# A change to a kernel

A Trainium2 kernel in raw Bass. Each change is traced through the code before it is run; then its result is given, and at the end why.

## The inputs

From the reference program:

~~~python
kernel_name = 'mk_xattn_seq_d4_seqx_r8_4c3444'
~~~

The reference program's inputs, by name, type and shape:

~~~text
x: float32 [8, 128, 256]
ctx_2048: float32 [8, 128, 256]
mask_BxS2_ik0: int32 [8, 128]
mask_BxS2_bf1: bool [8, 128]
mask_Bx1x2048_bf1: bool [8, 1, 256]
L0_xattn_Wqkv0: float32 [3072, 128]
L0_xattn_Wqkv1: float32 [3072, 128]
L0_xattn_Winj0: float32 [3072, 128]
L0_xattn_Winj1: float32 [3072, 128]
L0_xattn_Wo: float32 [128, 1024]
L0_xattn_bo: float32 [128]
L0_xattn_r_w_bias: float32 [16, 64]
L1_xattn_q_w: float32 [256, 256]
L1_xattn_q_b: float32 [256]
L1_xattn_kv_w: float32 [256, 512]
L1_xattn_kv_b: float32 [512]
L1_xattn_out_w: float32 [256, 256]
L1_xattn_out_b: float32 [256]
L1_xattn_postnorm_w: float32 [256]
L1_xattn_mlp_w1: float32 [256, 1024]
L1_xattn_mlp_b1: float32 [1024]
L1_xattn_mlp_w2: float32 [1024, 256]
L1_xattn_mlp_b2: float32 [256]
L2_xattn_ln1_w: float32 [256]
L2_xattn_ln1_b: float32 [256]
L2_xattn_q_w: float32 [256, 256]
L2_xattn_q_b: float32 [256]
L2_xattn_k_w: float32 [256, 256]
L2_xattn_k_b: float32 [256]
L2_xattn_v_w: float32 [256, 256]
L2_xattn_v_b: float32 [256]
L2_xattn_cproj_w: float32 [256, 256]
L2_xattn_cproj_b: float32 [256]
L2_xattn_ln2_w: float32 [256]
L2_xattn_ln2_b: float32 [256]
L2_xattn_fc_w: float32 [256, 1024]
L2_xattn_fc_b: float32 [1024]
L2_xattn_proj_w: float32 [1024, 256]
L2_xattn_proj_b: float32 [256]
L3_xattn_Wq: float32 [128, 128]
L3_xattn_bq: float32 [128]
L3_xattn_Wk: float32 [128, 128]
L3_xattn_bk: float32 [128]
L3_xattn_Wv: float32 [128, 128]
L3_xattn_bv: float32 [128]
~~~

## The kernel

This version passes the check below. Parts that the changes do not touch are left out, as marked.

~~~python
from contextlib import ExitStack
import concourse.bass as bass
from concourse import mybir
from concourse.alu_op_type import AluOpType as ALU
F32 = mybir.dt.float32
BF16 = mybir.dt.bfloat16
I32 = mybir.dt.int32
U8 = mybir.dt.uint8
ACT = mybir.ActivationFunctionType
AX_X = mybir.AxisListType.X
P = 128
B = 8
D = 256
NH = 16
HG = 4
NG = NH // HG
# ... lines 17 to 24 left out
NCOLS = sum(n for _, n in COLS.values())
# ... lines 26 to 30 left out
STEPS = {0: 4, 1: 2, 2: 1, 3: 4}
SC_BASE = {0: 0, 1: 16, 2: 24, 3: 28}
SC_N = 44
# ... lines 34 to 45 left out
PROJ = [f"qp{i}" for i in range(4)] + [f"kp{i}" for i in range(4)] + [f"vp{i}" for i in range(4)]
# ... lines 47 to 57 left out
def build(nc, z_in, ctxT_in, ctx_in, mask1, mask2, mask3, w0, wo, w1qk, w1v, w1o, w1a, w1b,
          w2qkv, w2o, w2a, w2b, w3, cols_in, rows_in, ident_in, hmask_in, sel_in, out):
    with ExitStack() as stack:
# ... lines 61 to 64 left out
        def sem(name):
            return stack.enter_context(nc.semaphore(name))
        MX = [ps(f"MX{i}") for i in range(2)]
        SC = [ps(f"SC{i}") for i in range(2)]
        PV = [ps(f"PV{i}") for i in range(2)]
        GP = [ps(f"GP{i}") for i in range(2)]
        W0 = sb("W0", [P, 6, 4, 512])
        WO = sb("WO", [P, 8, P])
# ... lines 73 to 77 left out
        WA = sb("WA", [P, 2, 1024])
        WB = sb("WB", [P, 8, D])
        W3 = sb("W3", [P, 3, P])
        cols = sb("cols", [P, NCOLS])
# ... lines 82 to 84 left out
        hmask = sb("hmask", [P, 8 + 16])
# ... lines 86 to 92 left out
        Q12 = work[:, 0:NH * P].rearrange("p (h l) -> p h l", l=P)
        Q3 = work[:].rearrange("p (h l) -> p h l", l=D)
        X, T, G = (work[:, 1024 * i:1024 * i + 1024] for i in range(3))
# ... lines 96 to 100 left out
        Q0 = sb("Q0", [P, NH, D])
        K0 = sb("K0", [P, 8, D])
        K0b = sb("K0b", [P, 2, 2, D], BF16)
        Qb = sb("Qb", [P, 2, HG, D], BF16)
        V0 = sb("V0", [P, 2, 1024])
# ... lines 106 to 109 left out
        nmT = sb("nmT", [P, 2, D], BF16)
        U3 = sb("U3", [P, NG, D])
        x0, lat, junk, rec = (U3[:, i, :] for i in range(4))
        K1 = sb("K1", [P, 2, D])
        K1b = sb("K1b", [P, 2, D], BF16)
        V1 = sb("V1", [P, 2, NH, 32])
        K2 = sb("K2", [P, 2, P])
        K2b = sb("K2b", [P, 2, P], BF16)
        V2 = sb("V2", [P, NH, 32])
        K3 = sb("K3", [P, D])
        K3b = sb("K3b", [P, D], BF16)
        V3 = V1
# ... lines 122 to 146 left out
        xn = xm
        stat3 = sb("stat3", [P, 4])
        C3 = sb("C3", [P, 4, D])
        scratch = nc.dram_tensor("scratch", [P, NG, D], F32, kind="Internal").ap()
        def col(name, i=0):
            return cols[:, COLS[name][0] + i:COLS[name][0] + i + 1]
        def colrange(name, a, b):
            return cols[:, COLS[name][0] + a:COLS[name][0] + b]
# ... lines 155 to 162 stand in the diff
        gp_full = [sem(f"gp_full{i}") for i in range(2)]
        sc_full, pv_done, den_done = sem("sc_full"), sem("pv_done"), sem("den_done")
        mx_done, s_hi, nm_ready, nmT_ready, p_ready, ps_ready = (
            sem(n) for n in ("mx_done", "s_hi", "nm_ready", "nmT_ready", "p_ready", "ps_ready"))
        (s_Q0, s_Qb, s_K0, s_V0, s_A0, s_x0, s_x0T, s_var0, s_pow0, s_latT, s_lat, s_hT, s_Qx, s_K1, s_K1b, s_V1, s_K2,
         s_K2b, s_V2, s_K3, s_K3b, s_v3, s_V3, s_Ax, s_U3) = (sem("s_" + n) for n in (
             "Q0", "Qb", "K0", "V0", "A0", "x0", "x0T", "var0", "pow0", "latT", "lat", "hT", "Qx", "K1", "K1b", "V1", "K2",
             "K2b", "V2", "K3", "K3b", "v3", "V3", "Ax", "U3"))
        (s_res1, s_res2, s_xa, s_ssq, s_var, s_pow, s_xb, s_oT, s_X, s_sq, s_T, s_th, s_G, s_x1, s_x3) = (
            sem("s_" + n) for n in ("res1", "res2", "xa", "ssq", "var", "pow", "xb", "oT", "X", "sq", "T", "th",
                                    "G", "x1", "x3"))
        (s_msk, s_xm, s_nst, s_ninv, s_xn, s_v, s_std, s_o3) = (
            sem("s_" + n) for n in ("msk", "xm", "nst", "ninv", "xn", "v", "std", "o3"))
        v_step, p_step, f_step, v_apart, p_apart = (
            sem(n) for n in ("v_step", "p_step", "f_step", "v_apart", "p_apart"))
# ... lines 178 to 181 left out
        class Order:
            def __init__(self, names, base, b):
                self.names, self.base, self.b = names, base, b
            def at(self, name):
                n = self.names.index(name)
                return n % 2, self.base + n // 2
            def bank_taken(self, name):
# ... lines 189 to 191 left out
                if n < 0:
                    name, k = (PROJ[n], 0) if is_first(self.b) else (BODY[n], self.b - 1)
# ... lines 194 to 203 left out
        prologue = Order(PROJ, 0, None)
# ... lines 205 to 223 left out
        class Apart:
# ... lines 225 to 228 left out
            def wait(self, *waits):
# ... lines 230 to 232 left out
                self.eng.tensor_tensor(self.scratch, half[:], half[:], ALU.add).then_inc(self.s, 1)
# ... lines 234 to 252 left out
        def unit_heads(L, g, u):
# ... lines 254 to 256 left out
            return list(range(HG * g, HG * g + HG)), u if L == 1 else 0, P
        def order_of_maxima(L):
            steps = STEPS[L]
# ... lines 260 to 263 left out
            for _, g, u in (unit for unit in MX_UNITS if unit[0] == L):
                at = g * steps - 1 if u == "T" else g * steps + u - steps - 1
                before[max(at, -1)].append((g, u))
            return before
        EARLY = {11: 2, 12: 2, 13: 1, 14: 1}
        def early_maxima(n):
# ... lines 270 to 272 left out
            at = sum(count for m, count in EARLY.items() if m < n)
            return units[at:at + EARLY.get(n, 0)]
# ... lines 275 to 279 left out
        assert len(BODY) % 2 == len(LAST) % 2 == 0
        block = stack.enter_context(nc.Block())
        @block.sync
        def _(sp):
            def load_mlp(a, c):
                sp.dma_start(WA[:], a).then_inc(ld_mlp, 16)
                sp.dma_start(WB[:], c).then_inc(ld_mlp, 16)
            sp.dma_start(zP[:], z_in[0]).then_inc(ld_proj, 16)
            sp.dma_start(uP[:], ctx_in[0]).then_inc(ld_proj, 16)
# ... lines 289 to 295 stand in the diff
            sp.dma_start(WO[:], wo).then_inc(ld_wo, 16)
            sp.dma_start(rows[:], rows_in.to_broadcast([P, NROWS])).then_inc(ld_rows, 16)
            for dst, src in ((W1QK, w1qk), (W1V, w1v), (W1O, w1o)):
                sp.dma_start(dst[:], src).then_inc(ld_w1, 16)
            load_mlp(w1a, w1b)
            for dst, src in ((W2QKV, w2qkv), (W2O, w2o)):
                sp.dma_start(dst[:], src).then_inc(ld_w2, 16)
            sp.dma_start(W3[:], w3).then_inc(ld_w3, 16)
            def store_batch(b):
                sp.wait_ge(s_o3, b + 1)
                sp.dma_start(out[b], C3[:, 3, :]).then_inc(st_out, 16)
            def body(b):
                wait(sp, s_V3, b)
                sp.dma_start(hT[:, :, 0:P], ctxT_in[b]).then_inc(ld_ctx, 16)
                sp.dma_start(uC[:], ctx_in[b]).then_inc(ld_ctx, 16)
                wait(sp, s_x0, b)
                sp.dma_start(zR[:], z_in[b]).then_inc(ld_res, 16)
                wait(sp, s_msk, N_MSK * b)
                sp.dma_start(m1row[0:1, :], mask1[b]).then_inc(ld_msk, 16)
                sp.dma_start(m1col[:], mask1[b].rearrange("o p -> p o")).then_inc(ld_msk, 16)
                sp.dma_start(m2row[0:1, :], mask2[b]).then_inc(ld_msk, 16)
                sp.dma_start(m2col[:], mask2[b].rearrange("o p -> p o")).then_inc(ld_msk, 16)
                sp.dma_start(m3row[:], mask3[b].to_broadcast([P, D])).then_inc(ld_msk, 16)
                for c in range(2):
                    sp.dma_start(m3col[:, c:c + 1], mask3[b][:, c * P:c * P + P].rearrange("o p -> p o"))\
                        .then_inc(ld_msk, 16)
                if not is_last(b):
                    for s in (s_Q0, s_K0, s_V0):
                        sp.wait_ge(s, 4 * b + 4)
                    sp.dma_start(zP[:], z_in[b + 1]).then_inc(ld_proj, 16)
                    sp.dma_start(uP[:], ctx_in[b + 1]).then_inc(ld_proj, 16)
                if not is_first(b):
                    store_batch(b - 1)
                sp.wait_ge(s_x1, b + 1)
                load_mlp(w2a, w2b)
                if not is_last(b):
                    sp.wait_ge(s_x3, b + 1)
                    load_mlp(w1a, w1b)
                sp.wait_ge(s_U3, 2 * b + 2)
                sp.dma_start(scratch, U3[:]).then_inc(st_u3, 16)
                sp.wait_ge(st_u3, 16 * b + 16)
                for q in range(3):
                    for g in range(NG):
                        src = scratch.rearrange("(s r) g i -> g s r i", r=32)[g][:, 8 * q:8 * q + 8, :]
                        sp.dma_start(C3[32 * g:32 * g + 32, q, :], src).then_inc(ld_c3, 16)
            every_batch(sp, body)
            store_batch(B - 1)
            sp.wait_ge(st_out, 16 * B)
        @block.tensor
        def _(pe):
            def project(name, o, k):
                bank, n = o.at(name)
                i = int(name[-1])
                if name in ("qp0", "kp0"):
                    pe.wait_ge(ld_proj, 32 * k + 32)
                if n >= 1 if isinstance(n, int) else True:
                    pe.wait_ge(*o.bank_taken(name))
                if name[0] in "qk":
                    for c in range(2):
                        piece, at = divmod((2 * i + c + (8 if name[0] == "k" else 0)) * P, 512)
                        pe.wait_ge(ld_w0[piece], 16)
                        for s in range(2):
                            dst = GP[bank][:, c * D + s * P:c * D + s * P + P]
                            pe.matmul(dst, W0[:, piece, 2 * s, at:at + P], zP[:, s * P:s * P + P],
                                      start=True, stop=False)
                            mm = pe.matmul(dst, W0[:, piece, 2 * s + 1, at:at + P], uP[:, s * P:s * P + P],
                                           start=False, stop=True)
                else:
                    s, w = divmod(i, 2)
                    pe.wait_ge(ld_w0[4 + w], 16)
                    pe.matmul(GP[bank][:], zP[:, s * P:s * P + P], W0[:, 4 + w, 2 * s, :], start=True, stop=False)
                    mm = pe.matmul(GP[bank][:], uP[:, s * P:s * P + P], W0[:, 4 + w, 2 * s + 1, :],
                                   start=False, stop=True)
                mm.then_inc(gp_full[bank], 1)
            def maxima_pass(b, L, Kb, mrow, ready):
                steps = STEPS[L]
                halves = 2 if L in (0, 3) else 1
                def ready_group(g):
                    pe.wait_ge(s_Qb, 16 * b + 4 * L + g + 1)
# ... lines 375 to 379 left out
                def maxima(g, u):
                    n = MX_UNITS.index((L, g, u))
                    dst = MX[n % 2]
                    wait(pe, *mx_bank_taken(b, n))
                    if mrow is not None:
                        keys = mrow.shape[1]
                        pe.matmul(dst[:].rearrange("p (a k) -> p a k", k=keys), sel[:, HG, :],
                                  mrow.unsqueeze(1).to_broadcast([P, 512 // keys, keys]), start=True, stop=False,
                                  skip_group_check=True)
                    if L in (0, 3):
                        parts = [(HG * g + u, s) for s in range(2)]
                    else:
                        per = HG // steps
                        parts = [(HG * g + per * u + j, 0) for j in range(per)]
                    w = 512 // len(parts)
                    for j, (h, s) in enumerate(parts):
                        mm = pe.matmul(dst[:, j * w:j * w + w], Qb[:, g % 2, h % HG, s * P:s * P + P], Kb(h),
                                       start=mrow is None, stop=True, skip_group_check=True)
                    mm.then_inc(mx_full[n % 2], 1)
                def shift_rows(g):
# ... lines 400 to 403 left out
                    if L == 2:
                        mm = pe.transpose(rows_out[0:16, 0:P], nm[:, g // 2].rearrange("p s k -> p (s k)"), identb[:])
                    else:
                        for s in range(halves):
                            mm = pe.transpose(rows_out[0:8, s * P:s * P + P], nm[:, g % 2, s, :], identb[:])
                    mm.then_inc(mx_full[n % 2], 1)
                def make(g, u):
# ... lines 411 to 416 left out
                return make
            def attention(b, o, L, make, K, Qf, V, v_ready, between=None, beside=None, amid=None):
                steps = STEPS[L]
                def scores(g, u):
                    n = SC_BASE[L] + g * steps + u
                    heads, kc, w = unit_heads(L, g, u)
                    wait(pe, p_ready, SC_N * b + n - 1)
                    if u == 0:
                        pe.wait_ge(nmT_ready, shifts(b, L, g))
                    for j, h in enumerate(heads):
# ... lines 427 to 435 stand in the diff
                    m = PV_BASE[L] + {0: 2 * g + u // 2, 3: g // 2}.get(L, g)
                    pe.wait_ge(p_ready, SC_N * b + n + 1)
                    if (kc == 0 if L == 0 else u == 0 and (L < 3 or g % 2 == 0)):
                        wait(pe, *pv_bank_taken(b, m))
                    at = w * (g % 2) if L == 3 else 0
                    for j, h in enumerate(heads):
                        if L == 0:
                            dst, v = PV[m % 2][64 * j:64 * j + 64, 0:D], V[:, kc, h * 64:h * 64 + 64]
                        else:
                            s = 32 * (h % HG)
                            dst, v = PV[m % 2][s:s + 32, at:at + w], V(h, kc)
                        mm = pe.matmul(dst, v, Pr[:, n % 4, j * w:j * w + w], start=(kc == 0),
                                       stop=(kc == 1 or L == 2), skip_group_check=True)
                    mm.then_inc(pv_done, 1)
                def denominator(c):
                    pe.wait_ge(ps_ready, 8 * b + c + 1)
                    for j in range(2):
                        mm = pe.matmul(PV[c % 2][64 * j:64 * j + 64, D:2 * D], ones[:],
                                       Psum[:, c % 2, j * D:j * D + D], start=True, stop=True,
                                       skip_group_check=True)
                    mm.then_inc(den_done, 1)
                def out_chunk(c):
                    bank, n = o.at("wo")
                    if c == 0:
                        pe.wait_ge(*o.bank_taken("wo"))
                        pe.wait_ge(ld_wo, 16)
                    pe.wait_ge(s_A0, 8 * b + c + 1)
                    mm = pe.matmul(GP[bank][:, 0:D], WO[:, c, :], A0[:, c, :], start=(c == 0), stop=(c == 7),
                                   skip_group_check=True)
                    if c == 7:
                        mm.then_inc(gp_full[bank], 1)
# ... lines 467 to 494 left out
            def maxima0(b):
                return maxima_pass(b, 0, lambda h: K0b[:, h // HG % 2, h // 2 % 2, :], None, [])
            def body(b):
# ... lines 498 to 508 left out
                def transpose_pair(name, src, ready):
                    g, full = begin(name, ready)
                    for c in range(2):
                        mm = pe.transpose(g[:, c * P:c * P + P], src[:, c * P:c * P + P], ident[:])
                    mm.then_inc(full, 1)
                def heads_T(name, W, rhs, width, *ready):
                    g, full = begin(name, *ready)
                    for m in range(2):
                        for c in range(2):
                            mm = pe.matmul(g[:, m * width:m * width + width], W[:, c, m * P:m * P + P], rhs(c),
                                           start=(c == 0), stop=(c == 1), skip_group_check=True)
                    mm.then_inc(full, 1)
                def slots_out(name, W, which):
                    g, full = begin(name)
                    for s in range(NG):
                        pe.wait_ge(s_Ax, 8 * b + 4 * which + s + 1)
                        mm = pe.matmul(g[:, 0:D], Ax[:, s, :], W[:, s, :], start=(s == 0), stop=(s == NG - 1))
                    mm.then_inc(full, 1)
                def mlp_in(name, *ready):
                    g, full = begin(name, *ready)
                    for j in range(4):
                        f = 4 * int(name[1]) + j
                        for c in range(2):
                            mm = pe.matmul(g[:, j * P:j * P + P], WA[:, c, f * P:f * P + P], oT[:, c, :],
                                           start=(c == 0), stop=(c == 1), skip_group_check=True)
                    mm.then_inc(full, 1)
                def mlp_out(name, which):
                    g, full = begin(name)
                    for f in range(8):
                        if f % 4 == 0:
# ... lines 539 to 545 stand in the diff
                for c in range(2):
                    mm = pe.transpose(PV[0][:, c * P:c * P + P], x0[:, c * P:c * P + P], ident[:])
                mm.then_inc(s_x0T, 1)
                fill("kp1", "kp2")
                heads_T("q1", W1QK[:, 0], lambda c: hT[:, c, P:D], P, (s_hT, b + 1), (ld_w1, 48))
                heads_T("k1", W1QK[:, 1], lambda c: hT[:, c, :], D, (ld_ctx, 32 * b + 32))
                def v1(name, kc):
                    g, full = begin(name)
                    for c in range(2):
                        mm = pe.matmul(g[:, 0:D], hT[:, c, kc * P:kc * P + P], W1V[:, c, :],
                                       start=(c == 0), stop=(c == 1))
                    mm.then_inc(full, 1)
                v1("v1", 1)
                def amid1():
                    wait(pe, *pv_bank_taken(b, 9))
                    for c in range(2):
                        mm = pe.transpose(PV[1][:, c * P:c * P + P], hT[:, c, P:D], ident[:])
                    mm.then_inc(s_latT, 1)
                    v1("v1c", 0)
# ... lines 565 to 571 stand in the diff
                transpose_pair("oT", xb, (s_xb, 3 * b + 1))
                fill("vp0")
                mlp_in("m0", (s_oT, 3 * b + 1), (ld_mlp, 64 * b + 32))
                mlp_in("m1")
                heads_T("k2", W2QKV[:, 1], lambda c: hT[:, c, 0:P], P, (ld_w2, 32))
                fill("vp1")
                mlp_out("w2", 0)
                fill("qp2")
                g, full = begin("v2")
                for c in range(2):
                    mm = pe.matmul(g[:, 0:D], hT[:, c, 0:P], W2QKV[:, 2, c, :], start=(c == 0), stop=(c == 1))
                mm.then_inc(full, 1)
                transpose_pair("yT", xb, (s_xb, 3 * b + 2))
                fill("vp2")
# ... lines 586 to 592 stand in the diff
                pe.matmul(g[:, 0:D], W3[:, 1, :], uC[:], start=True, stop=True).then_inc(full, 1)
                transpose_pair("yT2", xb, (s_xb, 3 * b + 3))
                g, full = begin("v3")
                for kc in range(2):
                    mm = pe.matmul(g[:, kc * P:kc * P + P], uC[:, kc * P:kc * P + P], W3[:, 2, :],
                                   start=True, stop=True, skip_group_check=True)
                mm.then_inc(full, 1)
                mlp_in("n0", (s_oT, 3 * b + 3), (ld_mlp, 64 * b + 64))
                mlp_in("n1")
                fill("vp3")
                mlp_out("w4", 1)
                g, full = begin("q3", (s_x3, b + 1))
                pe.matmul(g[:, 0:D], W3[:, 0, :], x3[:], start=True, stop=True).then_inc(full, 1)
                make = maxima_pass(b, 3, lambda h: K3b[:], b3row[:], [(s_K3b, b + 1)])
                make0 = None if is_last(b) else maxima0(b + 1)
                def beside(n):
# ... lines 609 to 621 stand in the diff
        @block.scalar
        def _(act):
            def take(o, name):
                bank, n = o.at(name)
                act.wait_ge(gp_full[bank], n + 1)
                return GP[bank]
            def project(name, o):
                g = take(o, name)
                i = int(name[-1])
                if name[0] == "k":
                    act.activation(K0[:, 2 * i:2 * i + 2, :].rearrange("p c l -> p (c l)"), g[:], ACT.Copy)\
                        .then_inc(s_K0, 1)
                else:
                    s, w = divmod(i, 2)
                    act.activation(V0[:, s, w * 512:w * 512 + 512], g[:], ACT.Copy).then_inc(s_V0, 1)
            def shift_rows(b, L, g):
# ... lines 638 to 641 left out
                act.activation(nmT[0:rows, ring, 0:w], MX[n % 2][:].bitcast(BF16)[0:rows, 0:w], ACT.Copy)\
                    .then_inc(nmT_ready, 1)
            def cast(b, L, g):
                j = 4 * L + g - 2
                k, j = (b - 1, j + 16) if j < 0 else (b, j)
                wait(act, mx_done, SC_N * k + SC_BASE[j // 4] + (j % 4 + 1) * STEPS[j // 4])
                dst = Qb[:, g % 2]
                if L == 0:
                    act.wait_ge(s_K0, 4 * b + g + 1)
                    act.activation(K0b[:, g % 2], K0[:, 2 * g:2 * g + 2, :], ACT.Copy)
                    act.wait_ge(s_Q0, 4 * b + g + 1)
                    src = Q0[:, HG * g:HG * g + HG, :]
                elif L == 3:
                    act.wait_ge(s_Qx, 12 * b + 9 + g)
                    src = Q3[:, HG * (g % 3):HG * (g % 3) + HG, :]
                else:
                    act.wait_ge(s_Qx, 12 * b + 4 * (L - 1) + g + 1)
                    dst, src = Qb[:, g % 2, :, 0:P], Q12[:, HG * g:HG * g + HG, :]
                act.activation(dst, src, ACT.Copy).then_inc(s_Qb, 1)
            def early(b):
                return [lambda: cast(b, 0, 0), lambda: cast(b, 0, 1), lambda: shift_rows(b, 0, 0)]
            def attention(b, L, scale, after=None, amid=None, filling=None):
                steps = STEPS[L]
                def exp(n):
                    kc = unit_heads(L, *divmod(n, steps))[1]
                    n += SC_BASE[L]
                    act.wait_ge(sc_full, SC_N * b + n + 1)
                    wait(act, pv_done, SC_N * b + n - 3)
                    if 4 <= n < 20:
                        act.wait_ge(ps_ready, 8 * b + (n - 4) // 2 + 1)
                    bias = {0: 0.0, 1: bcol[:, kc:kc + 1], 2: bcol[:, 2:3], 3: bcol[:, 3 + kc:4 + kc]}[L]
# ... lines 673 to 679 stand in the diff
                    if L == 2:
                        cast(b, L, 2)
                        cast(b, L, 3)
                    shift_rows(b, L, 0)
                    if L == 1:
                        cast(b, L, 2)
                    if filling:
                        filling()
                for n in range(NG * steps):
                    for g, u in order_of_maxima(L)[n]:
                        if u == "T":
                            shift_rows(b, L, g)
                    exp(n)
                    g, u = divmod(n + steps + 3, steps)
                    if L != 2 and u == 0 and 2 <= g < NG:
                        cast(b, L, g)
                    if after:
                        after(n)
            def std3(b):
                act.wait_ge(s_v, b + 1)
                wait(act, st_out, 16 * b)
                act.activation(C3[:, 3, :], C3[:, 1, :], ACT.Sqrt).then_inc(s_std, 1)
            def mlp(b, which, between, after=lambda: None):
                for i in range(2):
                    h = slice(512 * i, 512 * i + 512)
                    act.wait_ge(s_X, 4 * b + 2 * which + i + 1)
                    act.activation(T[:, h], X[:, h], ACT.Square, scale=GELU_A ** 0.5).then_inc(s_sq, 1)
                between()
                for i in range(2):
                    h = slice(512 * i, 512 * i + 512)
                    act.wait_ge(s_T, 4 * b + 2 * which + i + 1)
                    act.activation(T[:, h], T[:, h], ACT.Tanh, scale=GELU_C).then_inc(s_th, 1)
                after()
            def body(b):
# ... lines 714 to 730 left out
                def keys_bf16(K, Kb, s, sb):
                    act.wait_ge(s, b + 1)
                    act.activation(Kb, K, ACT.Copy).then_inc(sb, 1)
# ... lines 734 to 740 left out
                def keys1():
                    keys("k1", K1[:], [col("kb1", 0), col("kb1", 1)], D, s_K1)
                    keys_bf16(K1[:], K1b[:], s_K1, s_K1b)
                attention(b, 1, 1.0 / 16, amid=keys1, filling=latents)
# ... lines 745 to 748 left out
                mlp(b, 0, lambda: keys("k2", K2[:], [col("kb2", 0), col("kb2", 1)], P, s_K2),
                    lambda: keys_bf16(K2[:], K2b[:], s_K2, s_K2b))
# ... lines 751 to 753 left out
                attention(b, 2, 0.25, filling=lambda: fill("kp3"))
                keys("k3", K3[:].unsqueeze(1), [col("bk")], D, s_K3)
                turned("yT2", "ln2w", "ln2b")
                def squares():
                    act.wait_ge(s_v3, b + 1)
                    act.activation(V3[:, :, :, 8:16], V3[:, :, :, 0:8], ACT.Square).then_inc(s_V3, 1)
                mlp(b, 1, lambda: None, lambda: (squares(), keys_bf16(K3[:], K3b[:], s_K3, s_K3b)))
                fill("vp3")
                def sums(i):
                    act.wait_ge(pv_done, SC_N * b + SC_BASE[3] + 8 * i + 8)
                    wait(act, st_u3, 16 * b)
                    act.activation(U3[:, 2 * i:2 * i + 2, :].rearrange("p g i -> p (g i)"), PV[(PV_BASE[3] + i) % 2][:],
                                   ACT.Copy).then_inc(s_U3, 1)
                def after(n):
                    if n == 10:
                        sums(0)
                    if n in (8, 12, 14) and not is_last(b):
                        early(b + 1)[(8, 12, 14).index(n)]()
                attention(b, 3, 8.0 ** -0.5, after)
                sums(1)
                act.wait_ge(s_xm, b + 1)
# ... lines 775 to 785 stand in the diff
            std3(B - 1)
        @block.vector
        def _(dve):
            chain = Chain(dve, v_step, V_STEPS)
            ending = Chain(dve, f_step, F_STEPS)
            apart = Apart(dve, gate[:, 1:2], v_apart, 11)
            def take(o, name):
                bank, n = o.at(name)
                dve.wait_ge(gp_full[bank], n + 1)
                return GP[bank]
            def project(name, o):
                g = take(o, name)
                i = int(name[-1])
                for r in range(2):
                    p = slice(64 * r, 64 * r + 64)
                    bias = colrange("rwb", 2 * i, 2 * i + 2)[p].unsqueeze(2).to_broadcast([64, 2, D])
                    ins = dve.tensor_tensor(Q0[p, 4 * i + r:4 * i + r + 3:2, :],
                                            g[p, :].rearrange("p (c l) -> p c l", c=2), bias, ALU.add)
                ins.then_inc(s_Q0, 1)
            def maxima(b, L, g, u):
                steps = STEPS[L]
# ... lines 807 to 811 left out
                if halves == 2:
                    dst, a = mx[:, g % 2, :, u], 2
                elif L == 2:
                    dst, a = mx[:, g // 2, g % 2, :], HG
                else:
                    a = HG // steps
                    dst = mx[:, g % 2, 0, a * u:a * u + a]
                dve.tensor_reduce(dst, MX[n % 2][:].rearrange("p (a k) -> p a k", a=a), AX_X, ALU.max,
                                  negate=True).then_inc(mx_done, 1)
                if u == steps - 1 and (L != 2 or g % 2):
                    if L == 2:
                        m, at = (t[:, g // 2].rearrange("p s k -> p (s k)") for t in (mx, nm))
# ... lines 824 to 826 left out
                    dve.wait_ge(mx_done, SC_N * b + SC_BASE[L] + (g + 1) * steps)
# ... lines 828 to 830 left out
            def attention(b, L, after_step=None, amid=lambda: None):
                if L != 0:
                    for g, u in order_of_maxima(L)[-1]:
                        if (g, u) == (0, "T"):
                            amid()
                        maxima(b, L, g, u)
                for n in range(NG * STEPS[L]):
                    for unit in order_of_maxima(L)[n]:
                        maxima(b, L, *unit)
                    if after_step:
                        after_step(n)
            def quotient0(b, c):
# ... lines 843 to 845 left out
                dve.tensor_tensor(A0[:, c, :], PV[c % 2][:, 0:D], rec, ALU.mult).then_inc(s_A0, 1)
            def quotient(b, L, g):
                bank = PV[(PV_BASE[L] + g) % 2][:, 0:P]
                used = NG * (L - 1) + g
                apart.wait((s_Ax, 8 * b + used) if used else (s_A0, 8 * b + 8),
                           (pv_done, SC_N * b + SC_BASE[L] + (g + 1) * STEPS[L]))
                chain.step(dve.stream_shuffle(den, bank, [16 + r % 16 for r in range(32)]))
                chain.step(dve.reciprocal(den, den))
                dve.tensor_tensor(Ax[:, g, :], bank, den, ALU.mult).then_inc(s_Ax, 1)
            def blocks12(o, name, bias):
                g = take(o, name)
                for i in range(NG):
                    dve.scalar_tensor_tensor(
                        out=Q12[:, HG * i:HG * i + HG, :],
                        in0=g[:, i // 2 * P:i // 2 * P + P].unsqueeze(1).to_broadcast([P, HG, P]),
                        scalar=col(bias, i // 2),
                        in1=hmask[:, HG * (i % 2):HG * (i % 2) + HG].unsqueeze(2).to_broadcast([P, HG, P]),
                        op0=ALU.add, op1=ALU.mult).then_inc(s_Qx, 1)
            def block3(b, o, i):
                g = take(o, "q3")
# ... lines 866 to 875 stand in the diff
                    h = slice(512 * i, 512 * i + 512)
                    dve.tensor_tensor(X[:, h].rearrange("p (f k) -> p f k", k=P),
                                      g[:].rearrange("p (f k) -> p f k", k=P),
                                      colrange(bias, 4 * i, 4 * i + 4).unsqueeze(2).to_broadcast([P, 4, P]),
                                      ALU.add).then_inc(s_X, 1)
                for i in range(2):
                    h = slice(512 * i, 512 * i + 512)
                    dve.wait_ge(s_sq, 4 * b + 2 * which + i + 1)
                    dve.scalar_tensor_tensor(out=T[:, h], in0=T[:, h], scalar=1.0, in1=X[:, h], op0=ALU.add,
                                             op1=ALU.mult).then_inc(s_T, 1)
                for i in range(2):
                    h = slice(512 * i, 512 * i + 512)
                    dve.wait_ge(s_th, 4 * b + 2 * which + i + 1)
                    dve.scalar_tensor_tensor(out=G[:, h], in0=T[:, h], scalar=1.0, in1=X[:, h], op0=ALU.add,
                                             op1=ALU.mult).then_inc(s_G, 1)
            def layer_norm(b, src, ready, k, meanwhile=lambda: None):
# ... lines 892 to 894 left out
                dve.tensor_scalar(stat[:, 1:2], stat[:, 15:16], 1e-5, None, ALU.add).then_inc(s_var, 1)
                meanwhile()
                dve.wait_ge(s_pow, 3 * b + k)
                dve.tensor_scalar(xb[:], src[:], stat[:, 14:15], stat[:, 2:3], ALU.subtract, ALU.mult)\
                    .then_inc(s_xb, 1)
            def end3(b):
                ending.begin(b)
                dve.wait_ge(ld_c3, 16 * 3 * NG * (b + 1))
                ending.step(dve.reciprocal(C3[:, 2, :], C3[:, 2, :]))
                ending.step(dve.tensor_tensor(C3[:, 0, :], C3[:, 0, :], C3[:, 2, :], ALU.mult))
                ending.step(dve.tensor_tensor(C3[:, 1, :], C3[:, 1, :], C3[:, 2, :], ALU.mult))
                ending.step(dve.tensor_tensor(C3[:, 2, :], C3[:, 0, :], C3[:, 0, :], ALU.mult))
                ending.step(dve.tensor_tensor(C3[:, 1, :], C3[:, 1, :], C3[:, 2, :], ALU.subtract))
                dve.tensor_scalar(C3[:, 1, :], C3[:, 1, :], 0.0, None, ALU.max).then_inc(s_v, 1)
            def output3(b):
# ... lines 910 to 913 left out
                dve.tensor_tensor(C3[:, 3, :], C3[:, 3, :], m3[:], ALU.mult).then_inc(s_o3, 1)
                ending.end()
            def body(b):
# ... lines 917 to 923 left out
                def steps0(n):
                    if n == 4:
                        wait(dve, st_u3, 16 * b)
# ... lines 927 to 930 left out
                def v1(name, kc):
                    g = take(o, name)
                    dve.tensor_tensor(V1[:, kc, :, 0:16], g[:, 0:D].rearrange("p (h d) -> p h d", d=16),
                                      row("vb1").rearrange("p (h d) -> p h d", d=16), ALU.add).then_inc(s_V1, 1)
# ... lines 935 to 937 left out
                dve.wait_ge(ld_res, 16 * b + 16)
                g = take(o, "wo")
                dve.scalar_tensor_tensor(out=x0, in0=g[:, 0:D], scalar=col("bo"), in1=zR[:], op0=ALU.add,
                                         op1=ALU.add).then_inc(s_x0, 1)
# ... lines 942 to 949 left out
                dve.tensor_scalar(stat0[:, 16:18], stat0[:, 13:16:2], 1e-5, None, ALU.add).then_inc(s_var0, 1)
# ... lines 951 to 967 left out
                dve.tensor_tensor(xa[:], g[:, 0:D], res1[:], ALU.add).then_inc(s_xa, 1)
                dve.wait_ge(s_ssq, b + 1)
                dve.tensor_scalar(stat[:, 1:2], stat[:, 0:1], 1.0 / D, 1e-6, ALU.mult, ALU.add).then_inc(s_var, 1)
# ... lines 971 to 973 left out
                dve.tensor_scalar(xb[:], xa[:], stat[:, 2:3], None, ALU.mult).then_inc(s_xb, 1)
# ... lines 975 to 977 left out
                dve.scalar_tensor_tensor(out=x1[:], in0=g[:, 0:D], scalar=0.5, in1=res2[:], op0=ALU.mult,
                                         op1=ALU.add).then_inc(s_x1, 1)
                def meanwhile():
                    fill("qp2")
                    g = take(o, "v2")
                    dve.tensor_tensor(V2[:, :, 0:16], g[:, 0:D].rearrange("p (h d) -> p h d", d=16),
                                      row("vb2").rearrange("p (h d) -> p h d", d=16), ALU.add).then_inc(s_V2, 1)
                layer_norm(b, x1, (s_x1, b + 1), 2, meanwhile)
                blocks12(o, "q2", "qb2")
                attention(b, 2, lambda n: quotient(b, 2, n - 3) if n == 3 else None)
# ... lines 988 to 991 left out
                dve.tensor_tensor(xa[:], g[:, 0:D], res1[:], ALU.add).then_inc(s_xa, 1)
                layer_norm(b, xa, (s_xa, 2 * b + 2), 3)
                g = take(o, "v3")
                dve.tensor_tensor(V3[:, :, :, 0:8], g[:, 0:D].rearrange("p (c h d) -> p c h d", c=2, d=8),
                                  row("bv").rearrange("p (h d) -> p h d", d=8).unsqueeze(1)
                                  .to_broadcast([P, 2, NH, 8]), ALU.add).then_inc(s_v3, 1)
                mlp(b, o, ("n0", "n1"), "fcb", 1)
                g = take(o, "w4")
# ... lines 1000 to 1007 stand in the diff
                    if n == 3:
                        block3(b, o, 3)
# ... lines 1010 to 1016 stand in the diff
                apart.end()
# ... lines 1018 to 1031 stand in the diff
            every_batch(dve, body)
            end3(B - 1)
            output3(B - 1)
        @block.gpsimd
        def _(pool):
            chain = Chain(pool, p_step, P_STEPS)
            apart = Apart(pool, gate[:, 0:1], p_apart, 4)
            def power(b, k):
                pool.wait_ge(s_var, 3 * b + k)
                pool.tensor_tensor(stat[:, 2:3], stat[:, 1:2], half[:], ALU.pow).then_inc(s_pow, 1)
            def body(b):
                chain.begin(b)
                apart.begin(b)
                for c in range(8):
                    if c == 4:
                        apart.wait((ld_msk, 112 * b + 112))
                        for dst, src, value in (
# ... lines 1049 to 1051 left out
                            pool.tensor_scalar(dst, src, 0.0, value, ALU.is_equal, ALU.mult).then_inc(s_msk, 1)
                    n = 2 * c
                    pool.wait_ge(p_ready, SC_N * b + n + 2)
                    wait(pool, den_done, 8 * b + c - 1)
                    pool.tensor_tensor(Psum[:, c % 2, :], Pr[:, n % 4, :], Pr[:, (n + 1) % 4, :], ALU.add)\
                        .then_inc(ps_ready, 1)
                pool.wait_ge(s_var0, b + 1)
                pool.tensor_tensor(stat0[:, 18:20], stat0[:, 16:18], half[:].to_broadcast([P, 2]), ALU.pow)\
                    .then_inc(s_pow0, 1)
                pool.wait_ge(s_lat, b + 1)
                pool.tensor_tensor(res1[:], lat, row("ob1"), ALU.add).then_inc(s_res1, 1)
                pool.tensor_tensor(res2[:], lat, row("b2"), ALU.add).then_inc(s_res2, 1)
                apart.wait((s_o3, b))
                pool.tensor_scalar(m3[:], m3row[:], 0.0, None, ALU.add).then_inc(s_msk, 1)
# ... lines 1066 to 1068 left out
                pool.tensor_tensor(res1[:], x1[:], row("cb"), ALU.add).then_inc(s_res1, 1)
                power(b, 3)
                pool.tensor_tensor(res2[:], xa[:], row("pb"), ALU.add).then_inc(s_res2, 1)
                pool.wait_ge(s_x3, b + 1)
                pool.wait_ge(s_msk, N_MSK * (b + 1))
                pool.tensor_tensor(xm[:], x3[:], m3[:], ALU.mult).then_inc(s_xm, 1)
# ... lines 1075 to 1082 left out
                pool.tensor_tensor(xn[:], xn[:], m3[:], ALU.mult).then_inc(s_xn, 1)
# ... lines 1084 to 1090 left out
            pool.memset(ones[:], 1.0).then_inc(const_p, 1)
            pool.wait_ge(const_p, 1)
            pool.wait_ge(ld_rows, 16)
            every_batch(pool, body)
def launch_constants(np):
    ident = np.eye(P, dtype=np.float32)
    p = np.arange(P)
    hmask = np.concatenate([p[:, None] // 16 == np.arange(8)[None], p[:, None] // 8 == np.arange(16)[None]], axis=1)
# ... lines 1099 to 1105 left out
def kernel(**inputs):
# ... lines 1107 to 1130 left out
    ident, hmask, sel = launch_constants(np)
# ... lines 1132 to 1156 left out
~~~

## The check

Each version is built for the chip and then run in the instruction-level simulator with its race detector on. The run must end, and the outputs must be finite and agree with the reference within bounds. A version can fail by a data race, a semaphore race, a deadlock, NaN or inf, wrong values, a read of memory that it has not written, or a refusal by the build. The simulator fills memory that was never written with NaN and refuses most reads of bytes that still belong to an earlier tile.

## Change 1, to the kernel above

~~~diff
--- before.py
+++ after.py
@@ -155,8 +155,8 @@
         def row(name):
             return rows[:, ROWS[name][0]:ROWS[name][0] + ROWS[name][1]]
         ld_w0 = [sem(f"ld_w0_{i}") for i in range(6)]
-        ld_proj, ld_par, ld_rows, ld_wo, ld_w1, ld_w2, ld_w3, ld_mlp, ld_ctx, ld_res, ld_msk, ld_c3, st_u3, st_out = (
-            sem(n) for n in ("ld_proj", "ld_par", "ld_rows", "ld_wo", "ld_w1", "ld_w2", "ld_w3", "ld_mlp", "ld_ctx",
+        ld_proj, ld_cols, ld_par, ld_rows, ld_wo, ld_w1, ld_w2, ld_w3, ld_mlp, ld_ctx, ld_res, ld_msk, ld_c3, st_u3, st_out = (
+            sem(n) for n in ("ld_proj", "ld_cols", "ld_par", "ld_rows", "ld_wo", "ld_w1", "ld_w2", "ld_w3", "ld_mlp", "ld_ctx",
                              "ld_res", "ld_msk", "ld_c3", "st_u3", "st_out"))
         const_p, const_v = sem("const_p"), sem("const_v")
         mx_full = [sem(f"mx_full{i}") for i in range(2)]
@@ -289,7 +289,8 @@
             for i in range(6):
                 sp.dma_start(W0[:, i], w0[i]).then_inc(ld_w0[i], 16)
                 if i == 0:
-                    sp.dma_start(cols[:], cols_in).then_inc(ld_par, 16)
+                    sp.dma_start(cols[:], cols_in).then_inc(ld_cols, 16)
+                if i == 2:
                     sp.dma_start(ident[:], ident_in).then_inc(ld_par, 16)
                     sp.dma_start(hmask[:], hmask_in).then_inc(ld_par, 16)
                     sp.dma_start(sel32, sel_in).then_inc(ld_par, 16)
@@ -427,9 +428,9 @@
                         dst = SC[n % 2][:, j * w:j * w + w]
                         which, shift = (sel2[:, h % 8, :], g // 2) if L == 2 else (sel[:, h % HG, :], g % 2)
                         pe.matmul(dst, which, nmT[:, shift, 0:w], start=True, stop=False, skip_group_check=True)
-                        mm = pe.matmul(dst, K(h)[:, kc * P:kc * P + P], Qf(h), start=False, stop=True,
-                                       skip_group_check=True)
-                    mm.then_inc(sc_full, 1)
+                    pe.matmul(SC[n % 2][:].rearrange("p (h l) -> p h l", l=w), K(heads[0])[:, kc * P:kc * P + P],
+                              Qf(heads[0], len(heads)), start=False, stop=True, skip_group_check=True)\
+                        .then_inc(sc_full, 1)
                 def pv(g, u):
                     n = SC_BASE[L] + g * steps + u
                     heads, kc, w = unit_heads(L, g, u)
@@ -539,7 +540,7 @@
                             pe.wait_ge(s_G, 4 * b + 2 * which + f // 4 + 1)
                         mm = pe.matmul(g[:, 0:D], G[:, f * P:f * P + P], WB[:, f, :], start=(f == 0), stop=(f == 7))
                     mm.then_inc(full, 1)
-                attention(b, o, 0, maxima0(b), lambda h: K0[:, h // 2, :], lambda h: Q0[:, h, :], V0, (s_V0, 4 * b + 4),
+                attention(b, o, 0, maxima0(b), lambda h: K0[:, h // 2, :], lambda h, n: Q0[:, h:h + n, :], V0, (s_V0, 4 * b + 4),
                           lambda: fill("kp0"))
                 wait(pe, *pv_bank_taken(b, 8))
                 pe.wait_ge(s_x0, b + 1)
@@ -565,7 +566,7 @@
                     fill("qp0")
                 make = maxima_pass(b, 1, lambda h: K1b[:, h // 8, :], b1row[:],
                                    [(s_K1b, b + 1), (s_msk, N_MSK * b + N_MSK - 1)])
-                attention(b, o, 1, make, lambda h: K1[:, h // 8, :], lambda h: Q12[:, h, :],
+                attention(b, o, 1, make, lambda h: K1[:, h // 8, :], lambda h, n: Q12[:, h:h + n, :],
                           lambda h, kc: V1[:, kc, h, :], (s_V1, 2 * b + 2), amid=amid1)
                 slots_out("o1", W1O, 0)
                 fill("qp1")
@@ -586,7 +587,7 @@
                 heads_T("q2", W2QKV[:, 0], lambda c: oT[:, c, :], P, (s_oT, 3 * b + 2))
                 fill("kp3")
                 make = maxima_pass(b, 2, lambda h: K2b[:, h // 8, :], b2row[:], [(s_K2b, b + 1)])
-                attention(b, o, 2, make, lambda h: K2[:, h // 8, :], lambda h: Q12[:, h, :],
+                attention(b, o, 2, make, lambda h: K2[:, h // 8, :], lambda h, n: Q12[:, h:h + n, :],
                           lambda h, kc: V2[:, h, :], (s_V2, b + 1))
                 slots_out("o2", W2O, 1)
                 g, full = begin("k3", (ld_w3, 16))
@@ -609,13 +610,13 @@
                     if make0:
                         for unit in early_maxima(n):
                             make0(*unit)
-                attention(b, o, 3, make, lambda h: K3[:], lambda h: Q3[:, h % 12, :], lambda h, kc: V3[:, kc, h, :],
+                attention(b, o, 3, make, lambda h: K3[:], lambda h, n: Q3[:, h % 12:h % 12 + n, :], lambda h, kc: V3[:, kc, h, :],
                           (s_V3, b + 1), beside=beside, amid=lambda: fill("qp3"))
-            pe.wait_ge(const_v, 1)
-            pe.wait_ge(const_p, 1)
-            pe.wait_ge(ld_par, 64)
             for name in PROJ:
                 project(name, prologue, 0)
+            pe.wait_ge(const_v, 2)
+            pe.wait_ge(const_p, 1)
+            pe.wait_ge(ld_par, 48)
             for unit in early_maxima(None):
                 maxima0(0)(*unit)
             every_batch(pe, body)
@@ -673,7 +674,8 @@
                     act.activation(Pr[:, n % 4, :], SC[n % 2][:], ACT.Exp, bias=bias, scale=scale)\
                         .then_inc(p_ready, 1)
                 if L != 0:
-                    cast(b, L, 0)
+                    if L != 3:
+                        cast(b, L, 0)
                     if amid:
                         amid()
                     cast(b, L, 1)
@@ -775,11 +777,11 @@
                 for i, (src, func) in enumerate(((xm, ACT.Copy), (xm, ACT.Square), (m3, ACT.Copy))):
                     act.activation(junk3, src[:], func, accum_out=stat[:, 4 + i:5 + i]).then_inc(s_nst, 1)
                     act.wait_ge(s_nst, 3 * b + i + 1)
-            act.wait_ge(const_v, 1)
-            act.wait_ge(const_p, 1)
-            act.wait_ge(ld_par, 64)
             for name in PROJ[4:]:
                 project(name, prologue)
+            act.wait_ge(const_v, 2)
+            act.wait_ge(const_p, 1)
+            act.wait_ge(ld_cols, 16)
             for step in early(0):
                 step()
             every_batch(act, body)
@@ -866,10 +868,16 @@
                 at = HG * (i % 3)
                 if i == 3:
                     dve.wait_ge(sc_full, SC_N * b + SC_BASE[3] + 4)
-                dve.scalar_tensor_tensor(
-                    out=Q3[:, at:at + HG, :], in0=g[:, 0:D].unsqueeze(1).to_broadcast([P, HG, D]),
-                    scalar=col("bq"), in1=hmask[:, 8 + HG * i:8 + HG * i + HG].unsqueeze(2).to_broadcast([P, HG, D]),
-                    op0=ALU.add, op1=ALU.mult).then_inc(s_Qx, 1)
+                k = HG * i + 8
+                blocks = [(Q3[:, at:at + HG, :], s_Qx)]
+                if i == 0:
+                    dve.wait_ge(mx_done, SC_N * b + SC_BASE[2] + 3 * STEPS[2])
+                    blocks.insert(0, (Qb[:, 0], s_Qb))
+                for dst, s in blocks:
+                    dve.scalar_tensor_tensor(
+                        out=dst, in0=g[:, 0:D].unsqueeze(1).to_broadcast([P, HG, D]), scalar=col("bq"),
+                        in1=hmask[:, k:k + HG].unsqueeze(2).to_broadcast([P, HG, D]),
+                        op0=ALU.add, op1=ALU.mult).then_inc(s, 1)
             def mlp(b, o, names, bias, which):
                 for i, name in enumerate(names):
                     g = take(o, name)
@@ -1000,8 +1008,7 @@
                 dve.wait_ge(s_res2, 2 * b + 2)
                 dve.scalar_tensor_tensor(out=x3[:], in0=g[:, 0:D], scalar=0.5, in1=res2[:], op0=ALU.mult,
                                          op1=ALU.add).then_inc(s_x3, 1)
-                for i in range(2):
-                    block3(b, o, i)
+                block3(b, o, 0)
                 def steps3(n):
                     if n == 0:
                         fill("qp3")
@@ -1010,7 +1017,7 @@
                     if not is_last(b):
                         for unit in early_maxima(n):
                             maxima(b + 1, 0, *unit)
-                attention(b, 3, steps3, lambda: block3(b, o, 2))
+                attention(b, 3, steps3, lambda: (block3(b, o, 1), block3(b, o, 2)))
                 dve.wait_ge(s_nst, 3 * b + 3)
                 dve.reciprocal(stat[:, 7:8], stat[:, 6:7]).then_inc(s_ninv, 1)
                 chain.end()
@@ -1018,14 +1025,15 @@
             dve.memset(Q0[:], 0.0)
             dve.memset(nmT[:], 0.0)
             dve.memset(V1[:], 1.0)
-            dve.memset(V2[:], 1.0)
-            dve.wait_ge(ld_par, 64)
+            dve.memset(V2[:], 1.0).then_inc(const_v, 1)
+            dve.wait_ge(const_v, 1)
+            dve.wait_ge(ld_cols, 16)
+            for name in PROJ[:4]:
+                project(name, prologue)
+            dve.wait_ge(ld_par, 48)
             dve.tensor_copy(identb[:], ident[:])
             dve.tensor_copy(sel[:], sel32[:, 0:HG + 1, :])
             dve.tensor_copy(sel2[:], sel32[:, HG + 1:, :]).then_inc(const_v, 1)
-            dve.wait_ge(const_v, 1)
-            for name in PROJ[:4]:
-                project(name, prologue)
             for unit in early_maxima(None):
                 maxima(0, 0, *unit)
             dve.wait_ge(ld_rows, 16)
~~~

### Trace

1. The diff, hunk by hunk.
 - Semaphores: new `ld_cols`; `cols` counts there. `ld_par` now gets ident, hmask and sel32, which is 48, issued at `i == 2`.
 - `scores`: the per-head K matmul leaves the head loop. One matmul now covers the whole `SC[n % 2]` bank, and it carries the `sc_full` increment.
 - The `Qf` lambdas take `(h, n)` and return n heads of Q0, Q12 or Q3.
 - PE and ACT prologues: projections come before the constant waits, with `const_v` 2, `ld_par` 48 (PE) and `ld_cols` 16 (ACT).
 - ACT: `cast(b, 3, 0)` is dropped.
 - DVE `block3`: block 0 also writes `Qb[:, 0]` with `s_Qb`. Block 1 moves into `amid`.
 - DVE prologue: `const_v` counts twice, and projections precede the identb, sel and sel2 copies.

2. Loads. Three `ld_par` DMAs give 48, and the waits on PE and DVE are 48. `cols` has its own semaphore, so 16 means it has landed in full. DVE waits `ld_cols` before `colrange("rwb", ...)`, and ACT waits it before `early(0)`. `hmask` is read by DVE only after `ld_par` 48. Any `ld_par` wait in unprinted lines, and the buffer behind `sel32`, cannot be judged.

3. Prologue. Could a projection meet an unfinished memset of Q0? The V2 memset is last in the DVE queue, it increments `const_v` to 1, and DVE waits for 1 before `project`. PE projections read only W0, zP and uP under `ld_w0` and `ld_proj`. ACT projections write K0 and V0. PE reads sel, sel2 and ident after `const_v` 2 and `ld_par` 48. PE runs qp0..3, then kp and vp; DVE drains the former and ACT the latter, so no cycle appears.

4. `s_Qb` with two incrementers. For b=0, L=3, g=0 PE needs 13. ACT supplies 1 to 12, and the casts for L=2 g=2,3 feed all of attention 2, on which `x3` and then `q3` depend. DVE therefore adds the 13th after them. ACT adds the 14th in `cast(b, 3, 1)`, which waits `s_Qx` 10, reached by block 1 after block 0 in DVE's FIFO. The same holds at b=7 with 16·7 added. No wait is met by a different increment.

5. `Qb[:, 0]` reuse. The last reader is L=2 g=2. DVE waits `mx_done` at 44b+24+3, the same count the dropped cast used (j=10). Shape [P, 4, 256] matches the operands. For Q3, could PE read `Q3[:, 0:4]` before DVE writes it, given that `s_Qb` rises first? ACT takes `cast(b, 3, 1)` with `s_Qx` ≥ 12b+10 before `shift_rows(b, 3, 0)`, and PE's scores wait `nmT_ready`, so the Q3 write is ordered.

6. Block 1 in `amid`. ACT's cast 1 waits for it, and PE's g=1 maxima wait for that cast. DVE calls `amid` at `(0, "T")`. If `(3, 1, 0)` stood before `(3, 0, "T")` in `MX_UNITS` there would be a cycle; that list is left out, so nothing is claimed. Block 3 still comes last at n == 3, and `s_Qx` still totals 12 per batch. Block 1 writes work columns 1024..2047, the bytes of T, long after T was consumed for G.

7. Shapes of the wide matmul. L=0 has two heads of 256, and `V[:, kc, h * 64...]` with 64-row outputs puts two heads in each unit. They share `K0[:, h // 2]` if the first is even, as the projection layout indicates. L=1 and 2 have four heads of 128, with `h // 8` constant inside a group. L=3 has one K for all, and `h % 12 + 2` stays within 12. The output is 512 fp32, one bank, which is legal.

8. Accumulation bits in SC. Is the order start, start, wide accumulate still right? Take L=1, unit 0, bank SC[0] (n = 16). Head 0: `pe.matmul(dst, which, nmT..., start=True, stop=False)` on columns 0..127 clears the bank's bits and sets 0..127. Head 1, columns 128..255, again has `start=True`. The Trainium skill's PSUM page states that a `first_mm` matmul clears the bits of the whole 2 KiB bank over the written quadrants, not only its own columns. So the bits of 0..127 fall. Heads 2 and 3 repeat this. At the end only columns 384..511 have their bits set.

9. The wide matmul has `start=False`. It adds on 384..511 and overwrites 0..383, so the shifts of heads 0, 1 and 2 are lost. For L=0 and L=3 the first of two heads (columns 0..255) loses its shift. Before the change each head's K matmul followed its own start at once, so the later clear hit a finished sum. `skip_group_check=True` removes the group check's objection. The same happens on every unit, n = 0 to 43, in every batch.

10. What does the loss do? The shift is approximately minus the row maximum, per head and query. It is common to every key, hence to numerator and denominator: `Psum` and ones for L=0, the ones columns of V1 and V2, and the third sum of `C3`. Algebraically it cancels, so moderate scores would still give right outputs. The exponent, however, is now unbounded: `ACT.Exp` sees the raw scaled score. A scaled score above about 88 gives inf in Pr, then inf sums, and a reciprocal of 0 times inf gives NaN.

11. Are such scores present? The input ranges are not printed. The kernel spends 44 maxima units per batch, bf16 copies of Q and K, and transposes, only to build an approximate shift. That effort would serve nothing if raw exponentials were safe, which points to inputs that need it. This is inference, not proof.

12. Weighing. Ordering, counts and shapes close as far as printed. The certain fault is the lost shift in every bank. It shows as inf or NaN if scores are large, and cancels if they are small. Finite wrong values are less likely, because the shift cancels exactly in the quotient. The forecast is overflow, with a pass as the main alternative.

Verdict before the run: it produces NaN or inf (chance of passing: 32 in 100).

### Result

The version produced NaN or inf.

~~~text
NonfiniteError: dt.float32@SC1_set:[[512, 128], [1, 512]]_acted has 4 nonfinite elements, 0.006103515625%
~~~

## Trying a fix

Steps 8 and 9 found it. `SC1` is an odd unit's bank; its 4 nonfinite elements of 128 × 512 are 0.0061%, step 10's overflow in `ACT.Exp`. Only head `j == 0` may clear the bank, so every shift survives until the wide matmul.

~~~diff
--- before.py
+++ after.py
@@ -428,5 +428,5 @@
                         dst = SC[n % 2][:, j * w:j * w + w]
                         which, shift = (sel2[:, h % 8, :], g // 2) if L == 2 else (sel[:, h % HG, :], g % 2)
-                        pe.matmul(dst, which, nmT[:, shift, 0:w], start=True, stop=False, skip_group_check=True)
+                        pe.matmul(dst, which, nmT[:, shift, 0:w], start=(j == 0), stop=False, skip_group_check=True)
                     pe.matmul(SC[n % 2][:].rearrange("p (h l) -> p h l", l=w), K(heads[0])[:, kc * P:kc * P + P],
                               Qf(heads[0], len(heads)), start=False, stop=True, skip_group_check=True)\
~~~

The first shift clears the whole bank's bits on all partitions; later heads overwrite disjoint columns and set their bits, and the wide K matmul then adds on all 512 columns. No count, wait or space changes. The remaining risk is a second fault: the unprinted order of `MX_UNITS` around block 1, or head pairs from `unit_heads` that are not adjacent. Neither looks likely, so a pass is expected. Chance of passing: 88 in 100.

The patched version passed the check.

The pass confirms the cause: this one argument was the only line patched, and it cures the fault. Nothing of change 1 is given up: the wide K matmul and its single `sc_full` increment stay, and no wait is added. The printed code shows no other place to mend. The doubts over `MX_UNITS` and `unit_heads` rest on left-out lines. The patched version was not run on a chip.

## Why change 1 failed

The Trainium skill's PSUM page gives the rule: `first_mm` clears the written-bits of the whole 2 KiB bank in the quadrants written, and a later matmul without it overwrites where a bit is clear. In the passing kernel each head's K matmul directly followed its own start, so the later clear met a finished sum. The bit rule is measured on trn2, so a chip would lose the same shifts (not run).

The trace in hindsight. The forecast was right, by the real cause. Steps 8 and 9 decided it, and step 10 correctly separated the shift that cancels in the quotient from the overflow in `ACT.Exp`. The counts 13, 10, 44b+27 and columns 1024..2047 recompute as written. Step 11 was inference from the kernel's purpose; the message bears it out, since some raw scores do overflow. The `MX_UNITS` order doubted in step 6, and the `ld_par` waits and `sel32` buffer of step 2, rest on left-out lines. Those lines are unchanged in the patched version, which settles them for the check. The trace named no second fault, and the run showed none.

To carry over. When several per-slice accumulations in one PSUM bank are merged under one wide `start=False` matmul, check that no `start=True` matmul is issued into that bank and quadrant between the first slice's matmul and the wide one. A lost softmax shift cancels in the quotient, so follow it to the exponential's range.
